# A change to a kernel

A Trainium2 kernel in raw Bass. Each change is traced through the code before it is run; then its result is given, and at the end why.

## The inputs

From the reference program:

~~~python
kernel_name = 'mk_flamingo_gated_d4_seqx_r8_2e169e'
~~~

The reference program's inputs, by name, type and shape:

~~~text
x: float32 [16, 56, 256]
ctx_2048: float32 [16, 1500, 256]
mask_BxSxS2_ff0: float32 [16, 56, 1500]
mask_1xSxS2_ff0: float32 [1, 56, 1500]
g_xattn: float32 [4]
g_ffn: float32 [4]
L0_ffn_w_gate_up: float32 [1408, 256]
L0_ffn_w_down: float32 [256, 704]
L1_xattn_Wq: float32 [256, 256]
L1_xattn_Wg: float32 [256, 256]
L1_xattn_bg: float32 [256]
L1_xattn_Wkv: float32 [512, 256]
L1_xattn_Wo: float32 [256, 256]
L1_ffn_ln1_w: float32 [256]
L1_ffn_ln2_w: float32 [256]
L1_ffn_Wq: float32 [256, 4096]
L1_ffn_Wk: float32 [256, 512]
L1_ffn_Wv: float32 [256, 512]
L1_ffn_Wo: float32 [4096, 256]
L1_ffn_Wr: float32 [256, 32]
L1_ffn_expert_bias: float32 [32]
L1_ffn_Wg: float32 [32, 256, 128]
L1_ffn_Wu: float32 [32, 256, 128]
L1_ffn_Wd: float32 [32, 128, 256]
L1_ffn_Wsg: float32 [256, 128]
L1_ffn_Wsu: float32 [256, 128]
L1_ffn_Wsd: float32 [128, 256]
L2_xattn_wq: float32 [256, 256]
L2_xattn_bq: float32 [256]
L2_xattn_wk: float32 [256, 256]
L2_xattn_bk: float32 [256]
L2_xattn_wv: float32 [256, 256]
L2_xattn_bv: float32 [256]
L2_xattn_wo: float32 [256, 256]
L2_xattn_bo: float32 [256]
L2_ffn_W_fc: float32 [1024, 256]
L2_ffn_W_proj: float32 [256, 1024]
L3_xattn_Wq: float32 [256, 2048]
L3_xattn_bq: float32 [2048]
L3_xattn_Wk: float32 [256, 512]
L3_xattn_bk: float32 [512]
L3_xattn_Wv: float32 [256, 512]
L3_xattn_bv: float32 [512]
L3_xattn_Wo: float32 [2048, 256]
L3_xattn_qn_w: float32 [128]
L3_xattn_kn_w: float32 [128]
L3_ffn_expert_bias: float32 [8]
L3_ffn_gate_w: float32 [8, 256]
L3_ffn_w1: float32 [8, 128, 256]
L3_ffn_w2: float32 [8, 256, 128]
L3_ffn_w3: float32 [8, 128, 256]
L3_ffn_sw1: float32 [128, 256]
L3_ffn_sw2: float32 [256, 128]
L3_ffn_sw3: float32 [128, 256]
~~~

## The kernel

This version passes the check below. Parts that the changes do not touch are left out, as marked.

~~~python
from contextlib import ExitStack
import numpy as np
import concourse.bass as bass
from concourse import mybir
F32 = mybir.dt.float32
BF16 = mybir.dt.bfloat16
ALU = mybir.AluOpType
ACT = mybir.ActivationFunctionType
AX = mybir.AxisListType
B, SQ, D, SK = 16, 56, 256, 1500
PAIRS = B // 2
SLOT = 64
KC = 125
NKC = SK // KC
THIRD = SK // 3
HEADS = 16
# ... lines 17 to 43 left out
class Stage:
    def __init__(self, nc, ctx, name, sems, kept=""):
        self.nc, self.ctx, self.name = nc, ctx, name
        self.sem = {}
        for s in (sems + " " + kept).split():
            self.sem[s] = ctx.enter_context(nc.semaphore(f"{name}_{s}"))
        self.nums = [self.sem[s].num for s in sems.split()]
        self.kept = [self.sem[s].num for s in kept.split()]
    def sb(self, name, shape, dt=F32):
        return self.ctx.enter_context(self.nc.sbuf_tensor(f"{self.name}_{name}", shape, dt))
    def ps(self, name, shape, dt=F32):
        return self.ctx.enter_context(self.nc.psum_tensor(f"{self.name}_{name}", shape, dt))
    def reset(self, nums=None):
        first = None
        nums = sorted(nums or self.nums)
        for n, after in zip(nums, nums[1:] + [None]):
            first = n if first is None else first
            if after != n + 1:
                self.nc.sync.sem_clear(range(first, n + 1))
                first = None
        self.nc.all_engine_barrier()
def tile_of(x, t):
    return x[:, bass.ds(t, 1), :].rearrange("p a n -> p (a n)")
def spread(col, shape):
    return col.unsqueeze(2).to_broadcast([col.shape[0], col.shape[1], shape])
def again(row, times):
    return row.unsqueeze(1).to_broadcast([row.shape[0], times, row.shape[1]])
class LayernormBuffers:
    def __init__(self, st):
        self.x, self.xn, self.xnT = st.sb("x", [128, D]), st.sb("xn", [128, D]), st.sb("xnT", [128, 2, 128])
        self.stats, self.mv = st.sb("stats", [128, 6]), st.sb("mv", [128, 2])
        self.var, self.rstd = st.sb("var", [128, 1]), st.sb("rstd", [128, 1])
def layernorm_vector(v, s, step, ln, x_tile, n=0):
    v.tensor_copy(ln.x[:, :], x_tile).then_inc(s["v"], 1)
    v.wait_ge(s["v"], step())
    v.bn_stats(ln.stats[:, :], ln.x[:, :]).then_inc(s["v"], 1)
    v.wait_ge(s["v"], step())
    v.bn_aggr(ln.mv[:, :], ln.stats[:, :]).then_inc(s["v"], 1)
    v.wait_ge(s["v"], step())
    v.tensor_scalar(ln.var[:, :], ln.mv[:, 1:2], 1e-5, None, ALU.add).then_inc(s["var_ready"], 1)
    v.wait_ge(s["rstd_ready"], n + 1)
    v.tensor_scalar(ln.xn[:, :], ln.x[:, :], ln.mv[:, 0:1], ln.rstd[:, 0:1],
                    ALU.subtract, ALU.mult).then_inc(s["xn_ready"], 1)
def layernorm_pool(g, s, ln, minus_half, n=0):
    g.wait_ge(s["var_ready"], n + 1)
    g.tensor_tensor(ln.rstd[:, :], ln.var[:, :], minus_half[:, 0:1], ALU.pow).then_inc(s["rstd_ready"], 1)
# ... lines 90 to 93 left out
    v.tensor_reduce(scale, src, AX.X, ALU.max, apply_absolute_value=True).then_inc(s["v"], 1)
# ... lines 95 to 104 left out
class Banks:
    def __init__(self, st, name, count):
        self.tiles = [st.ps(f"{name}{j}", [128, 512]) for j in range(count)]
        self.filled_sems = [st.sem[f"filled_{name}{j}"] for j in range(count)]
        self.copied_sems = [st.sem[f"copied_{name}{j}"] for j in range(count)]
        self.order = {}
    def number(self, *keys):
        for key in keys:
            assert key not in self.order, key
            self.order[key] = len(self.order)
    def where(self, key):
        return self.order[key] % len(self.tiles), self.order[key] // len(self.tiles)
    def take(self, pe, key):
        j, n = self.where(key)
        if n:
            pe.wait_ge(self.copied_sems[j], n)
        return self.tiles[j], self.filled_sems[j]
    def get(self, eng, key):
        j, n = self.where(key)
        eng.wait_ge(self.filled_sems[j], n + 1)
        return self.tiles[j], self.copied_sems[j]
    def filled(self, eng, key):
        j, n = self.where(key)
        eng.wait_ge(self.filled_sems[j], n + 1)
    def copied(self, eng, key):
        j, n = self.where(key)
        eng.wait_ge(self.copied_sems[j], n + 1)
def bank_sems(name, count):
    return " ".join(f"filled_{name}{j} copied_{name}{j}" for j in range(count))
ROUND_TILES = 2
RB = 2 * ROUND_TILES
def attention_plan(kind):
    if kind == 0:
        plan = [("L", 0), ("Q", 0)]
# ... lines 139 to 150 left out
        plan = [("L", 0), ("K", 0), ("Q", 0), ("V", (0, 0, 2)), ("Q2", 0), ("V", (0, 2, 4)), ("QT", 0), ("V", (0, 4, 6))]
    else:
        plan = [("L", 0), ("V", (0, 0, 4)), ("Q", 0), ("K", (0, 0)), ("QT", 0), ("K", (0, 1)), ("KT", (0, 0)), ("K", (0, 2)),
                ("KT", (0, 1)), ("V", (0, 4, 9)), ("KT", (0, 2)), ("V", (0, 9, 12))]
# ... lines 155 to 176 left out
def cross_attention(nc, core, kind, w, gate):
    KV, FULL, QW = 4, 512, HEADS * 128
    with ExitStack() as ctx:
        st = Stage(nc, ctx, f"xa{kind}",
                   "load padded scales_done stored v w_ready "
                   "var_ready rstd_ready xn_ready q_ready q_rows heads_ready squared summed norm_ready scaled "
                   "top_done neg_max exp_done recip p_ready weighed o_cut_done oT_ready added "
                   + bank_sems("s", 4) + " " + bank_sems("t", 3) + " " + bank_sems("o", 1),
                   kept="ctx_in0 ctx_in1 values_in0 values_in1 mask_in0 mask_in1")
        s = st.sem
        sb, tb, ob = Banks(st, "s", 4), Banks(st, "t", 3), Banks(st, "o", 1)
        c = core.consts
        ident = c[:, C_IDENT:C_IDENT + 128]
        ln = LayernormBuffers(st)
        ctxT = [st.sb(f"ctxT{i}", [128, 2, SK]) for i in range(2 if kind == 0 else 1)]
        mask = [st.sb(f"mask{i}", [128, SK]) for i in range(2 if kind == 2 else 1)]
        masked = [st.sb(f"masked{i}", [128, SK]) for i in range(2)]
        probs = [st.sb(f"probs{i}", [128, SK]) for i in range(2)]
        probsT = [st.sb(f"probsT{i}", [KC, NKC, 128]) for i in range(2 if kind == 3 else 4)]
        tops = [st.sb(f"tops{i}", [128, 3]) for i in range(2)]
        neg_max, sums, recip = (st.sb(n, [128, 8 * RB]) for n in ("neg_max", "sums", "recip"))
# ... lines 198 to 200 left out
            keysT = st.sb("keysT", [128, 2, SK])
            values = [st.sb("values", [KC, NKC, D])] * 2
# ... lines 203 to 205 left out
            outT = st.sb("outT", [128, 2, 128])
# ... lines 207 to 216 left out
            scale, inv = st.sb("scale", [128, 1]), st.sb("inv", [128, 1])
# ... lines 218 to 222 left out
            keysT = st.sb("keysT", [128, KV, SK])
            values = [st.sb("values", [KC, NKC, FULL])] * 2
            wq, wk, wv = st.sb("wq", [128, 2, QW]), st.sb("wk", [128, 2, FULL]), st.sb("wv", [128, 2, FULL])
            wo = st.sb("wo", [128, HEADS, D])
# ... lines 227 to 234 left out
            outT = st.sb("outT", [128, HEADS, 128])
        plan = attention_plan(kind)
        row_items, first_row = [], {}
        for op, at in plan if kind == 3 else []:
# ... lines 239 to 245 left out
        for op, at in plan:
# ... lines 247 to 471 left out
                    def turn(m):
                        pe.wait_ge(s["p_ready"], m + 1)
                        for q in range(3):
                            bank, filled = tb.take(pe, (m, q))
                            for i in range(4):
                                n = 4 * q + i
                                mm = pe.transpose(bank[0:KC, i * 128:(i + 1) * 128], probs[m % 2][:, n * KC:(n + 1) * KC], ident)
                            mm.then_inc(filled, 1)
# ... lines 480 to 773 left out
    v.tensor_reduce(scale, src, AX.X, ALU.max, apply_absolute_value=True).then_inc(s["v"], 1)
# ... lines 775 to 784 left out
def ffn_int8(nc, core, w, gate):
    INNER = 704
# ... lines 787 to 789 left out
    with ExitStack() as ctx:
        st = Stage(nc, ctx, "f0", "load stored scales_done v up_ints down_ints q_ready var_ready rstd_ready xn_ready "
                                  "gate_scaled silu_done hidden added " + bank_sems("s", 4) + " " + bank_sems("t", 2))
        s = st.sem
        sb, tb = Banks(st, "s", 4), Banks(st, "t", 2)
        ln = LayernormBuffers(st)
# ... lines 796 to 800 left out
        scale, inv = st.sb("scale", [128, 2]), st.sb("inv", [128, 2])
        work = st.sb("work", [128, INNER])
# ... lines 803 to 924 left out
def linear_attention(nc, core, w, gate):
    V0 = D
    HV = 129
    with ExitStack() as ctx:
        st = Stage(nc, ctx, "x1", "load v ones ctx_in var_ready rstd_ready xn_ready exp_q exp_g q_feature g_ready "
                                  "k_taken v_taken exp_k cut_k k_feature kv_done kv_cut att weighed gated added "
                   + bank_sems("s", 4) + " " + bank_sems("o", 2) + " " + bank_sems("t", 2))
        s = st.sem
        sb, ob, tb = Banks(st, "s", 4), Banks(st, "o", 2), Banks(st, "t", 2)
        c = core.consts
        ident = c[:, C_IDENT:C_IDENT + 128]
        ln = LayernormBuffers(st)
# ... lines 937 to 947 left out
        att = st.sb("att", [128, D])
# ... lines 949 to 1136 left out
def ffn_ternary(nc, core, w, gate):
    HID, GROUP = 1024, 64
    with ExitStack() as ctx:
        st = Stage(nc, ctx, "f2", "load v ints weights var_ready rstd_ready xn_ready relu hidden summed ms_ready "
                                  "h_rstd gate_ready added " + bank_sems("s", 4) + " " + bank_sems("t", 2))
        s = st.sem
        sb, tb = Banks(st, "s", 4), Banks(st, "t", 2)
        ident = core.consts[:, C_IDENT:C_IDENT + 128]
        ln = LayernormBuffers(st)
# ... lines 1146 to 1152 left out
        relu, hidden, junk = (st.sb(n, [128, HID]) for n in ("relu", "hidden", "junk"))
        hiddenT = st.sb("hiddenT", [128, HID // 128, 128])
        ms, rstd, gated = st.sb("ms", [128, 1]), st.sb("h_rstd", [128, 1]), st.sb("gated", [128, 1])
# ... lines 1156 to 1223 left out
        with nc.Fori(0, PAIRS) as t:
            with nc.Block() as block:
# ... lines 1226 to 1280 left out
                def _(g):
                    layernorm_pool(g, s, ln, core.minus_half)
                    g.wait_ge(s["ms_ready"], 1)
                    g.tensor_tensor(rstd[:, :], ms[:, :], core.minus_half[:, 0:1], ALU.pow).then_inc(s["h_rstd"], 1)
            st.reset()
TOKENS = B * SQ
TOK_TILE = 2 * SQ
class Router:
    def __init__(self, st, experts, k, bias, normalise):
        self.experts, self.k, self.bias, self.normalise = experts, k, bias, normalise
        self.wide = max(experts, 16)
        self.score, self.sel = st.sb("score", [128, experts]), st.sb("sel", [128, experts])
# ... lines 1293 to 1295 left out
        self.weights = st.sb("weights", [128, experts])
        self.weightsT = st.sb("weightsT", [experts, 128])
    def vector(self, v, s, step):
        n = self.experts
        v.tensor_scalar(self.score[:, :], self.score[:, :], 1.0, None, ALU.add).then_inc(s["v"], 1)
        v.wait_ge(s["v"], step())
        v.reciprocal(self.score[:, :], self.score[:, :]).then_inc(s["v"], 1)
        v.wait_ge(s["v"], step())
        v.tensor_tensor(self.biased[:, 0:n], self.score[:, :], self.bias[:, :], ALU.add).then_inc(s["v"], 1)
# ... lines 1305 to 1312 left out
            v.wait_ge(s["v"], step())
        v.match_replace(self.left[:, :], self.top[:, :], self.biased[:, :], 3.0e38).then_inc(s["v"], 1)
        v.wait_ge(s["v"], step())
        v.tensor_tensor(self.sel[:, :], self.left[:, 0:n], self.biased[:, 0:n], ALU.not_equal).then_inc(s["v"], 1)
        v.wait_ge(s["v"], step())
        if not self.normalise:
            v.tensor_tensor(self.weights[:, :], self.sel[:, :], self.score[:, :], ALU.mult).then_inc(s["routed"], 1)
            return
        v.tensor_tensor(self.sel[:, :], self.sel[:, :], self.score[:, :], ALU.mult).then_inc(s["v"], 1)
        v.wait_ge(s["v"], step())
        v.tensor_reduce(self.total[:, :], self.sel[:, :], AX.X, ALU.add).then_inc(s["v"], 1)
        v.wait_ge(s["v"], step())
# ... lines 1325 to 1362 stand in the diff
        probsT = [st.sb(f"probsT{i}", [128, 512]) for i in range(2)]
        outT = st.sb("outT", [128, NH, 2, SLOT])
        with nc.Block() as block:
            @block.sync
            def _(sy):
                for dst, src in ((wq, w["L1_ffn_Wq"]), (wo, w["L1_ffn_Wo"]), (wk, w["L1_ffn_Wk"]), (wv, w["L1_ffn_Wv"]),
                                 (wr, w["L1_ffn_Wr"])):
                    sy.dma_start(dst[:, :, :], src.rearrange("(k p) n -> p k n", p=128)).then_inc(s["load"], 16)
                sy.dma_start(bias_all[:, :], w["L1_ffn_expert_bias"].unsqueeze(0).to_broadcast([128, 32])).then_inc(s["load"], 16)
                sy.wait_ge(s["load"], 16 * 6)
            @block.vector
            def _(v):
# ... lines 1375 to 1576 stand in the diff
        st = Stage(nc, ctx, "f3a", "load v var_ready rstd_ready xn_ready tok_ready logit_exp routed stored " + bank_sems("t", 2))
        s = st.sem
        tb = Banks(st, "t", 2)
        ident = core.consts[:, C_IDENT:C_IDENT + 128]
        ln = LayernormBuffers(st)
        wr, bias_all = st.sb("wr", [128, 2, 8]), st.sb("bias_all", [128, 8])
        router = Router(st, 8, 2, bias_all, False)
        with nc.Block() as block:
            @block.sync
            def _(sy):
                sy.dma_start(wr[:, :, :], w["f3_gateT"].rearrange("(k p) n -> p k n", p=128)).then_inc(s["load"], 16)
# ... lines 1588 to 1590 left out
        tb.number("xnT", "logit", "wT")
        with nc.Fori(0, PAIRS) as t:
            with nc.Block() as block:
                @block.sync
                def _(sy):
                    tb.copied(sy, "wT")
                    store_weights(sy, s, t, router, w["f3_weights"])
                @block.tensor
                def _(pe):
                    pe.wait_ge(s["xn_ready"], 1)
                    bank, filled = tb.take(pe, "xnT")
                    transpose_pair(pe, bank, ln.xn, ident).then_inc(filled, 1)
                    tb.copied(pe, "xnT")
                    bank, filled = tb.take(pe, "logit")
                    for k in range(2):
                        mm = pe.matmul(bank[:, 0:8], ln.xnT[:, k, :], wr[:, k, :], start=(k == 0), stop=(k == 1))
                    mm.then_inc(filled, 1)
                    pe.wait_ge(s["routed"], 1)
                    bank, filled = tb.take(pe, "wT")
                    pe.transpose(bank[0:8, 0:128], router.weights[:, :], ident).then_inc(filled, 1)
                @block.vector
                def _(v):
                    step = Tally()
                    layernorm_vector(v, s, step, ln, tile_of(core.x, t))
                    tb.copied(v, "xnT")
                    for k in range(2):
                        v.tensor_copy(tokT[:, k, bass.ds(t, 1), :, :].rearrange("p a b q -> p (a b) q"),
# ... lines 1618 to 1632 left out
def experts(nc, core, name, gate, tokT, residual, wgu_dram, wd_dram, weights_dram, count, scale_gate):
    HALF = TOKENS // 2
    PER = 4
    with ExitStack() as ctx:
        st = Stage(nc, ctx, name, "load weights_in padded scaled_a scaled_b silu_done act_ready down_done summed drained "
                                  "turned added " + bank_sems("s", 4))
        s = st.sem
        sb = Banks(st, "s", 4)
        sums = [[st.ps(f"sum{o}{h}", [128, 512]) for h in range(2)] for o in range(2)]
        ident = core.consts[:, C_IDENT:C_IDENT + 128]
        wgu = [st.sb(f"wgu{i}", [128, 2, 2 * 128]) for i in range(PER)]
        wd = [st.sb(f"wd{i}", [128, D]) for i in range(PER)]
        weight = [st.sb(f"weight{i}", [128, TOKENS]) for i in range(PER)]
# ... lines 1646 to 1649 left out
        def columns(k, h):
            return tokT[:, k, 4 * h:4 * h + 4, :, :].rearrange("p t b q -> p (t b q)")
# ... lines 1652 to 1666 left out
            def take(pe, key):
                j, n = bank_of[key]
                if n:
                    pe.wait_ge(sb.copied_sems[j], n)
                return sb.tiles[j], sb.filled_sems[j]
            def get(eng, key):
                j, n = bank_of[key]
                eng.wait_ge(sb.filled_sems[j], n + 1)
                return sb.tiles[j], sb.copied_sems[j]
            def copied(eng, key):
                j, n = bank_of[key]
                eng.wait_ge(sb.copied_sems[j], n + 1)
# ... lines 1679 to 1805 left out
def transformer_moe(nc, core, w, gate):
    with ExitStack() as ctx:
        residual = ctx.enter_context(nc.sbuf_tensor("f1_residual", [128, PAIRS, D], F32))
        tokT = ctx.enter_context(nc.sbuf_tensor("f1_tokT", [128, 2, PAIRS, 2, SQ], F32))
        transformer_front(nc, core, w, residual, tokT)
        experts(nc, core, "f1b", gate, tokT, residual, w["f1_wgu"], w["f1_wd"], w["f1_weights"], 32, False)
def token_moe(nc, core, w, gate):
    with ExitStack() as ctx:
        tokT = ctx.enter_context(nc.sbuf_tensor("f3_tokT", [128, 2, PAIRS, 2, SQ], F32))
# ... lines 1815 to 1820 left out
class Core:
    def __init__(self, sb):
        self.x, self.consts = sb("x_all", [128, PAIRS, D]), sb("tables", [128, C_END])
        self.gates, self.columns = sb("tanh_gates", [128, 8]), sb("column_vectors", [128, N_COLUMNS])
        self.ident_bf, self.minus_half = sb("ident_bf", [128, 128], BF16), sb("minus_half", [128, 1])
    def column(self, name):
        at = 0
        for key, (_, n) in COLUMNS.items():
            if key == name:
                return self.columns[:, at:at + n]
            at += n
def program(nc, A, out, scratch, stages):
    with ExitStack() as ctx:
        def sb(name, shape, dt=F32):
            return ctx.enter_context(nc.sbuf_tensor(name, shape, dt))
        core = Core(sb)
# ... lines 1837 to 1883 left out
def _laid_out(inputs):
# ... lines 1885 to 1887 left out
    ctx = a.pop("ctx_2048")
# ... lines 1889 to 1909 left out
def kernel(**inputs):
# ... lines 1911 to 1914 left out
    A = {k: nc.dram_tensor(k, v.shape, mybir.dt.from_np(v.dtype), kind="ExternalInput").ap() for k, v in arrays.items()}
    scratch = {"f0_scales": nc.dram_tensor("f0_scales", (13 * 128,), F32, kind="Internal").ap(),
               "x2_scales": nc.dram_tensor("x2_scales", (2 * D,), F32, kind="Internal").ap(),
               "f1_weights": nc.dram_tensor("f1_weights", (32, B * SQ), F32, kind="Internal").ap(),
               "f3_weights": nc.dram_tensor("f3_weights", (8, B * SQ), F32, kind="Internal").ap()}
# ... lines 1920 to 1924 left out
~~~

## The check

Each version is built for the chip and then run in the instruction-level simulator with its race detector on. The run must end, and the outputs must be finite and agree with the reference within bounds. A version can fail by a data race, a semaphore race, a deadlock, NaN or inf, wrong values, a read of memory that it has not written, or a refusal by the build. The simulator fills memory that was never written with NaN and refuses most reads of bytes that still belong to an earlier tile.

## Change 1, to the kernel above

~~~diff
--- before.py
+++ after.py
@@ -1325,38 +1325,58 @@
         v.reciprocal(self.total[:, :], self.total[:, :]).then_inc(s["v"], 1)
         v.wait_ge(s["v"], step())
         v.tensor_scalar(self.weights[:, :], self.sel[:, :], self.total[:, 0:1], None, ALU.mult).then_inc(s["routed"], 1)
-def store_weights(sy, s, t, router, dram):
-    n = router.experts
+def store_weights(sy, s, t, router, dram, before=0):
     sy.dma_start(dram.rearrange("e (t b q) -> e t b q", b=2, q=SQ)[:, bass.ds(t, 1), :, :].rearrange("e a b q -> e (a b) q"),
                  router.weightsT[:, :].rearrange("e (b q) -> e b q", b=2)[:, :, 0:SQ]).then_inc(s["stored"], 16)
-    sy.wait_ge(s["stored"], 16)
+    sy.wait_ge(s["stored"], 16 * (before + 1))
+def front_plan(tiles):
+    plan = [("P", 0, 0), ("V", 0, 0)] + [("R", 0, i) for i in range(5)] + [("P", 1, 0)] + [("R", 0, i) for i in range(5, 9)]
+    for u in range(tiles):
+        ahead = [("V", u + 1, 0)] + [("R", u + 1, i) for i in range(9)] if u + 1 < tiles else []
+        behind = [("A", u - 1, i) for i in range(4)] if u else []
+        late = [(h, u - 1, 0) for h in ("H0", "H1", "H2", "H3")] if u else []
+        for i in range(4):
+            plan += [("S", u, i)] + ahead[:1] + behind[:1] + [("N", u, i - 1)] * (i > 0)
+            ahead, behind = ahead[1:], behind[1:]
+        plan += late[:1] + ahead[:1] + [("N", u, 3)]
+        ahead, late = ahead[1:], late[1:]
+        for n in range(8):
+            plan += [("T", u, n)] + ahead[:1] + late[:1] * (n % 2) + [("O", u, n - 1)] * (n > 0)
+            ahead, late = ahead[1:], late[1:] if n % 2 else late
+            if n == 4 and u + 2 < tiles:
+                plan += [("P", u + 2, 0)]
+        plan += [("O", u, 7)]
+    return plan + [("A", tiles - 1, i) for i in range(4)] + [(h, tiles - 1, 0) for h in ("H0", "H1", "H2", "H3")]
 def transformer_front(nc, core, w, residual, tokT):
-    NH, KV, HD = 32, 4, 128
+    NH, KV, HD, TILES = 32, 4, 128, 4
     GROUPS = 1 + NH // 4
     with ExitStack() as ctx:
-        st = Stage(nc, ctx, "f1a", "load made v var_ready rstd_ready xn_ready squared sq_ready ms_ready h_rstd h_ready hT_ready "
-                                   "cos_done turned_v turned_p rope masked exp_done p_ready routed logit_exp x2_ready tok_ready stored "
-                   + bank_sems("s", 4) + " " + bank_sems("t", 4))
+        st = Stage(nc, ctx, "f1a", "load made v var_ready rstd_ready xn_ready squared ms_ready h_rstd h_ready half_done "
+                                   "cos_done turned_v turned_p rope masked exp_done p_ready routed x2_ready tok_ready stored "
+                   + bank_sems("s", 4) + " " + bank_sems("t", 3) + " " + bank_sems("a", 1))
         s = st.sem
-        sb, tb = Banks(st, "s", 4), Banks(st, "t", 4)
+        sb, tb, ab = Banks(st, "s", 4), Banks(st, "t", 3), Banks(st, "a", 1)
         c = core.consts
         ident = c[:, C_IDENT:C_IDENT + 128]
         cos, sin = c[:, C_COS:C_COS + SLOT], c[:, C_SIN:C_SIN + SLOT]
         ln = LayernormBuffers(st)
+        normed = [st.sb(f"normed{i}", [128, D]) for i in range(3)]
         wq, wo = st.sb("wq", [128, 2, NH * HD]), st.sb("wo", [128, NH, D])
         wk, wv, wr = st.sb("wk", [128, 2, KV * HD]), st.sb("wv", [128, 2, KV * HD]), st.sb("wr", [128, 2, 32])
         bias_all = st.sb("bias_all", [128, 32])
         router = Router(st, 32, 8, bias_all, True)
         junk = st.sb("junk", [128, D])
         ms, rstd = st.sb("ms", [128, 1]), st.sb("h_rstd", [128, 1])
-        h_row, hT = st.sb("h_row", [128, D]), st.sb("hT", [128, 2, 128])
+        h_row = st.sb("h_row", [128, D])
+        in_T = [st.sb(f"in_T{i}", [128, 2, 128]) for i in range(2)]
+        out_T = st.sb("out_T", [128, 2, 128])
         x2 = st.sb("x2", [128, D])
         raw = [st.sb(f"raw{i}", [128, 4, 2, SLOT]) for i in range(2)]
         by_cos = st.sb("by_cos", [128, 4, 2, SLOT])
         by_sin = [st.sb(f"by_sin{i}", [128, 4, 2, SLOT]) for i in range(2)]
-        keysT = st.sb("keysT", [128, KV, 2, SLOT])
-        queriesT = st.sb("queriesT", [128, 2, NH, SLOT])
-        values = st.sb("values", [128, KV * HD])
+        keysT = [st.sb(f"keysT{i}", [128, KV, 2, SLOT]) for i in range(2)]
+        queriesT = [st.sb(f"queriesT{i}", [128, 2, NH, SLOT]) for i in range(2)]
+        values = [st.sb(f"values{i}", [128, KV * HD]) for i in range(2)]
         soft = [st.sb(f"soft{i}", [128, 8, SQ]) for i in range(2)]
         tops, sums = st.sb("tops", [128, 8]), st.sb("sums", [128, 8])
         probs = [st.sb(f"probs{b}", [128, 16, 2, SLOT]) for b in range(2)]
@@ -1375,202 +1395,279 @@
                 for tile in probs:
                     v.memset(tile[:, :, :, :], 0.0).then_inc(s["made"], 1)
         st.reset()
-        tb.number(("hT", 0))
-        sb.number("v", *[("rope", i) for i in range(GROUPS)])
-        for b in range(2):
-            sb.number(*[("s", b, u) for u in range(2)])
-            for g in range(KV):
-                tb.number(("pT", b, g), ("o", b, g))
-        tb.number("att", ("hT", 1), "logit", "wT")
-        with nc.Fori(0, PAIRS) as t:
+        plan = front_plan(TILES)
+        norms = {}
+        for op, u, n in plan:
+            if op in ("P", "H0"):
+                norms[op, u] = len(norms)
+            if op in ("P", "H1"):
+                tb.number(("hT", op, u))
+            if op == "V":
+                sb.number(("v", u))
+            if op == "R":
+                sb.number(("rope", u, n))
+            if op == "S":
+                sb.number(("s", u, n))
+            if op == "T":
+                tb.number(("pT", u, n))
+            if op == "O":
+                tb.number(("o", u, n))
+            if op == "A" and n == 0:
+                ab.number(("att", u))
+            if op == "H2":
+                tb.number(("logit", u))
+            if op == "H3":
+                tb.number(("wT", u))
+        with nc.Fori(0, PAIRS // TILES) as t:
             with nc.Block() as block:
                 @block.sync
                 def _(sy):
-                    tb.copied(sy, "wT")
-                    store_weights(sy, s, t, router, w["f1_weights"])
+                    for u in range(TILES):
+                        tb.copied(sy, ("wT", u))
+                        store_weights(sy, s, t * TILES + u, router, w["f1_weights"], u)
                 @block.tensor
                 def _(pe):
-                    def rows_to_columns(i):
-                        pe.wait_ge(s["h_ready"], i + 1)
-                        bank, filled = tb.take(pe, ("hT", i))
+                    def rows_to_columns(op, u):
+                        pe.wait_ge(s["h_ready"], norms["P" if op == "P" else "H0", u] + 1)
+                        bank, filled = tb.take(pe, ("hT", op, u))
                         transpose_pair(pe, bank, h_row, ident).then_inc(filled, 1)
-                        pe.wait_ge(s["hT_ready"], 2 * i + 1)
-                        tb.copied(pe, ("hT", i))
-                    rows_to_columns(0)
-                    bank, filled = sb.take(pe, "v")
-                    for k in range(2):
-                        mm = pe.matmul(bank[:, :], hT[:, k, :], wv[:, k, :], start=(k == 0), stop=(k == 1))
-                    mm.then_inc(filled, 1)
-                    for i in range(GROUPS):
-                        bank, filled = sb.take(pe, ("rope", i))
-                        for h in range(4):
-                            weight, at = (wk, h * HD) if i == 0 else (wq, (4 * (i - 1) + h) * HD)
+                    def columns_made(op, u):
+                        pe.wait_ge(s["half_done"], norms["P" if op == "P" else "H0", u] + 1)
+                        tb.copied(pe, ("hT", op, u))
+                    for op, u, n in plan:
+                        if op in ("P", "H1"):
+                            rows_to_columns(op, u)
+                        elif op == "V":
+                            columns_made("P", u)
+                            bank, filled = sb.take(pe, ("v", u))
                             for k in range(2):
-                                mm = pe.matmul(bank[:, h * 128:(h + 1) * 128], weight[:, k, at:at + HD], hT[:, k, :],
-                                               start=(k == 0), stop=(k == 1))
-                        mm.then_inc(filled, 1)
-                    pe.wait_ge(s["rope"], GROUPS)
-                    for b in range(2):
-                        for u in range(2):
-                            bank, filled = sb.take(pe, ("s", b, u))
+                                mm = pe.matmul(bank[:, :], in_T[u % 2][:, k, :], wv[:, k, :], start=(k == 0), stop=(k == 1))
+                            mm.then_inc(filled, 1)
+                        elif op == "R":
+                            bank, filled = sb.take(pe, ("rope", u, n))
+                            for h in range(4):
+                                weight, at = (wk, h * HD) if n == 0 else (wq, (4 * (n - 1) + h) * HD)
+                                for k in range(2):
+                                    mm = pe.matmul(bank[:, h * 128:(h + 1) * 128], weight[:, k, at:at + HD], in_T[u % 2][:, k, :],
+                                                   start=(k == 0), stop=(k == 1))
+                            mm.then_inc(filled, 1)
+                        elif op == "S":
+                            b = n // 2
+                            if n == 0:
+                                pe.wait_ge(s["rope"], GROUPS * (u + 1))
+                            bank, filled = sb.take(pe, ("s", u, n))
                             for j in range(8):
-                                i = 8 * u + j
-                                mm = pe.matmul(bank[:, j * SQ:(j + 1) * SQ], queriesT[:, b, 2 * i:2 * i + 2, :].rearrange("p h q -> p (h q)"),
-                                               keysT[:, i // 4, b, 0:SQ], start=True, stop=True)
+                                i = 8 * (n % 2) + j
+                                mm = pe.matmul(bank[:, j * SQ:(j + 1) * SQ],
+                                               queriesT[u % 2][:, b, 2 * i:2 * i + 2, :].rearrange("p h q -> p (h q)"),
+                                               keysT[u % 2][:, i // 4, b, 0:SQ], start=True, stop=True)
                             mm.then_inc(filled, 1)
-                    sb.copied(pe, "v")
-                    for b in range(2):
-                        for g in range(KV):
-                            if g % 2 == 0:
-                                pe.wait_ge(s["p_ready"], 2 * b + g // 2 + 1)
-                            bank, filled = tb.take(pe, ("pT", b, g))
+                        elif op == "T":
+                            if n % 2 == 0:
+                                pe.wait_ge(s["p_ready"], 4 * u + n // 2 + 1)
+                            bank, filled = tb.take(pe, ("pT", u, n))
                             for j in range(4):
                                 mm = pe.transpose(bank[:, j * 128:(j + 1) * 128],
-                                                  probs[b][:, 4 * g + j, :, :].rearrange("p b q -> p (b q)"), ident)
+                                                  probs[n // 4][:, 4 * (n % 4) + j, :, :].rearrange("p b q -> p (b q)"), ident)
                             mm.then_inc(filled, 1)
-                            tb.copied(pe, ("pT", b, g))
-                            bank, filled = tb.take(pe, ("o", b, g))
-                            pe.matmul(bank[:, :], values[:, g * HD:(g + 1) * HD], probsT[g % 2][:, :], start=True,
+                        elif op == "O":
+                            if n == 0:
+                                sb.copied(pe, ("v", u))
+                            tb.copied(pe, ("pT", u, n))
+                            bank, filled = tb.take(pe, ("o", u, n))
+                            pe.matmul(bank[:, :], values[u % 2][:, n % 4 * HD:(n % 4 + 1) * HD], probsT[n % 2][:, :], start=True,
                                       stop=True).then_inc(filled, 1)
-                    for g in range(2, 4):
-                        tb.copied(pe, ("o", 1, g))
-                    bank, filled = tb.take(pe, "att")
-                    for h in range(NH):
-                        mm = pe.matmul(bank[:, 0:D], outT[:, h, :, :].rearrange("p b q -> p (b q)"), wo[:, h, :], start=(h == 0), stop=(h == NH - 1))
-                    mm.then_inc(filled, 1)
-                    rows_to_columns(1)
-                    bank, filled = tb.take(pe, "logit")
-                    for k in range(2):
-                        mm = pe.matmul(bank[:, 0:32], hT[:, k, :], wr[:, k, :], start=(k == 0), stop=(k == 1))
-                    mm.then_inc(filled, 1)
-                    pe.wait_ge(s["routed"], 1)
-                    bank, filled = tb.take(pe, "wT")
-                    pe.transpose(bank[0:32, 0:128], router.weights[:, :], ident).then_inc(filled, 1)
+                        elif op == "A":
+                            if n == 0:
+                                for i in (5, 6, 7):
+                                    tb.copied(pe, ("o", u, i))
+                            bank, filled = ab.take(pe, ("att", u)) if n == 0 else (ab.tiles[0], ab.filled_sems[0])
+                            for h in range(8 * n, 8 * n + 8):
+                                mm = pe.matmul(bank[:, 0:D], outT[:, h, :, :].rearrange("p b q -> p (b q)"), wo[:, h, :],
+                                               start=(h == 0), stop=(h == NH - 1), skip_group_check=True)
+                            if n == 3:
+                                mm.then_inc(filled, 1)
+                        elif op == "H2":
+                            columns_made("H1", u)
+                            bank, filled = tb.take(pe, ("logit", u))
+                            for k in range(2):
+                                mm = pe.matmul(bank[:, 0:32], out_T[:, k, :], wr[:, k, :], start=(k == 0), stop=(k == 1))
+                            mm.then_inc(filled, 1)
+                        elif op == "H3":
+                            pe.wait_ge(s["routed"], u + 1)
+                            bank, filled = tb.take(pe, ("wT", u))
+                            pe.transpose(bank[0:32, 0:128], router.weights[:, :], ident).then_inc(filled, 1)
                 @block.vector
                 def _(v):
                     step = Tally()
-                    def rmsnorm(src, i):
+                    def rmsnorm(src, key):
+                        i = norms[key]
                         v.wait_ge(s["squared"], i + 1)
                         v.tensor_scalar(ms[:, :], ms[:, :], 1.0 / D, 1e-5, ALU.mult, ALU.add).then_inc(s["ms_ready"], 1)
                         v.wait_ge(s["h_rstd"], i + 1)
+                        if i:
+                            before = [k for k in norms if norms[k] == i - 1][0]
+                            tb.filled(v, ("hT", "P" if before[0] == "P" else "H1", before[1]))
                         v.tensor_scalar(h_row[:, :], src[:, :], rstd[:, 0:1], None, ALU.mult).then_inc(s["h_ready"], 1)
-                    layernorm_vector(v, s, step, ln, tile_of(core.x, t))
-                    rmsnorm(ln.xn, 0)
-                    for i in range(GROUPS):
-                        sb.copied(v, ("rope", i))
-                        src, turn = raw[i % 2], by_sin[i % 2]
-                        if i:
-                            v.wait_ge(s["rope"], i)
+                    def turn(u, i):
+                        r = GROUPS * u + i
+                        sb.copied(v, ("rope", u, i))
+                        src, turned = raw[i % 2 ^ u % 2], by_sin[i % 2 ^ u % 2]
+                        if r:
+                            v.wait_ge(s["rope"], r)
+                        if i == 0 and u >= 2:
+                            sb.filled(v, ("s", u - 2, 3))
                         v.tensor_tensor(by_cos[:, :, :, :].rearrange("p h b q -> p (h b) q"), src[:, :, :, :].rearrange(
                             "p h b q -> p (h b) q"), again(cos, 8), ALU.mult).then_inc(s["cos_done"], 1)
-                        v.tensor_tensor(turn[0:64, :, :, :].rearrange("p h b q -> p (h b) q"), src[64:128, :, :, :].rearrange(
+                        v.tensor_tensor(turned[0:64, :, :, :].rearrange("p h b q -> p (h b) q"), src[64:128, :, :, :].rearrange(
                             "p h b q -> p (h b) q"), again(sin[64:128, :], 8), ALU.mult).then_inc(s["turned_v"], 1)
-                        v.wait_ge(s["cos_done"], i + 1)
-                        v.wait_ge(s["turned_v"], i + 1)
-                        v.wait_ge(s["turned_p"], i + 1)
-                        dst = keysT[:, :, :, :] if i == 0 else queriesT[:, :, 4 * (i - 1):4 * i, :].rearrange("p b h q -> p h b q")
-                        v.tensor_tensor(dst, by_cos[:, :, :, :], turn[:, :, :, :], ALU.add).then_inc(s["rope"], 1)
-                    def mask_scores(n):
-                        b, u = n // 2, n % 2
+                        v.wait_ge(s["cos_done"], r + 1)
+                        v.wait_ge(s["turned_v"], r + 1)
+                        v.wait_ge(s["turned_p"], r + 1)
+                        dst = keysT[u % 2][:, :, :, :] if i == 0 else \
+                            queriesT[u % 2][:, :, 4 * (i - 1):4 * i, :].rearrange("p b h q -> p h b q")
+                        v.tensor_tensor(dst, by_cos[:, :, :, :], turned[:, :, :, :], ALU.add).then_inc(s["rope"], 1)
+                    def mask_scores(u, n):
                         work = soft[n % 2]
-                        bank, copied = sb.get(v, ("s", b, u))
+                        if 4 * u + n >= 2:
+                            v.wait_ge(s["p_ready"], 4 * u + n - 1)
+                        bank, copied = sb.get(v, ("s", u, n))
                         v.scalar_tensor_tensor(out=work[:, :, :], in0=bank[:, 0:8 * SQ].rearrange("p (j q) -> p j q", j=8),
                                                scalar=float(np.float32(1.0 / np.sqrt(np.float32(HD)))),
                                                in1=again(c[:, C_KEEP0:C_KEEP0 + SQ], 8), op0=ALU.mult,
                                                op1=ALU.mult).then_inc(copied, 1)
-                        sb.copied(v, ("s", b, u))
+                        sb.copied(v, ("s", u, n))
                         v.tensor_tensor(work[:, :, :], work[:, :, :], again(c[:, C_ADD1:C_ADD1 + SQ], 8), ALU.add).then_inc(s["v"], 1)
                         v.wait_ge(s["v"], step())
+                        if 4 * u + n:
+                            v.wait_ge(s["masked"], 4 * u + n)
                         v.tensor_reduce(tops[:, :], work[:, :, :], AX.X, ALU.max).then_inc(s["v"], 1)
                         v.wait_ge(s["v"], step())
                         v.tensor_tensor(work[:, :, :], work[:, :, :], spread(tops[:, :], SQ), ALU.subtract).then_inc(s["masked"], 1)
-                    def normalise(n):
-                        b, u = n // 2, n % 2
+                    def normalise(u, n):
                         work = soft[n % 2]
-                        v.wait_ge(s["exp_done"], n + 1)
-                        if n:
-                            v.wait_ge(s["p_ready"], n)
+                        v.wait_ge(s["exp_done"], 4 * u + n + 1)
+                        if 4 * u + n:
+                            v.wait_ge(s["p_ready"], 4 * u + n)
                         v.tensor_reduce(sums[:, :], work[:, :, :], AX.X, ALU.add).then_inc(s["v"], 1)
                         v.wait_ge(s["v"], step())
                         v.reciprocal(sums[:, :], sums[:, :]).then_inc(s["v"], 1)
                         v.wait_ge(s["v"], step())
-                        v.tensor_tensor(probs[b][:, 8 * u:8 * u + 8, b, 0:SQ], work[:, :, :], spread(sums[:, :], SQ),
+                        b, at = n // 2, n % 2 * 8
+                        if u:
+                            for i in (2 * n, 2 * n + 1):
+                                tb.filled(v, ("pT", u - 1, i))
+                        v.tensor_tensor(probs[b][:, at:at + 8, b, 0:SQ], work[:, :, :], spread(sums[:, :], SQ),
                                         ALU.mult).then_inc(s["p_ready"], 1)
-                    for n in range(4):
-                        if n >= 2:
-                            v.wait_ge(s["p_ready"], n - 1)
-                        mask_scores(n)
-                        if n:
-                            normalise(n - 1)
-                    normalise(3)
-                    bank, copied = tb.get(v, "att")
-                    v.tensor_tensor(x2[:, :], bank[:, 0:D], ln.xn[:, :], ALU.add).then_inc(copied, 1)
-                    tb.copied(v, "att")
-                    v.tensor_copy(tile_of(residual, t), x2[:, :]).then_inc(s["x2_ready"], 1)
-                    rmsnorm(x2, 1)
-                    tb.copied(v, ("hT", 1))
-                    v.wait_ge(s["hT_ready"], 3)
-                    for k in range(2):
-                        v.tensor_copy(tokT[:, k, bass.ds(t, 1), :, :].rearrange("p a b q -> p (a b) q"),
-                                      hT[:, k, :].rearrange("p (b q) -> p b q", b=2)[:, :, 0:SQ]).then_inc(s["tok_ready"], 1)
-                    v.wait_ge(s["logit_exp"], 1)
-                    router.vector(v, s, step)
+                    for op, u, n in plan:
+                        if op == "P":
+                            layernorm_vector(v, s, step, ln, tile_of(core.x, t * TILES + u), u)
+                            v.wait_ge(s["xn_ready"], u + 1)
+                            v.tensor_copy(normed[u % 3][:, :], ln.xn[:, :]).then_inc(s["v"], 1)
+                            v.wait_ge(s["v"], step())
+                            rmsnorm(ln.xn, (op, u))
+                        elif op == "R":
+                            turn(u, n)
+                        elif op == "S":
+                            mask_scores(u, n)
+                        elif op == "N":
+                            normalise(u, n)
+                        elif op == "H0":
+                            bank, copied = ab.get(v, ("att", u))
+                            v.tensor_tensor(x2[:, :], bank[:, 0:D], normed[u % 3][:, :], ALU.add).then_inc(copied, 1)
+                            ab.copied(v, ("att", u))
+                            v.tensor_copy(tile_of(residual, t * TILES + u), x2[:, :]).then_inc(s["x2_ready"], 1)
+                            rmsnorm(x2, (op, u))
+                        elif op == "H1":
+                            v.wait_ge(s["half_done"], norms["H0", u] + 1)
+                            tb.copied(v, ("hT", "H1", u))
+                            for k in range(2):
+                                v.tensor_copy(tokT[:, k, bass.ds(t * TILES + u, 1), :, :].rearrange("p a b q -> p (a b) q"),
+                                              out_T[:, k, :].rearrange("p (b q) -> p b q", b=2)[:, :, 0:SQ]).then_inc(s["tok_ready"], 1)
+                        elif op == "H2":
+                            tb.copied(v, ("logit", u))
+                            if u:
+                                tb.filled(v, ("wT", u - 1))
+                            router.vector(v, s, step)
                 @block.scalar
                 def _(a):
-                    def columns(i, weight):
-                        bank, copied = tb.get(a, ("hT", i))
-                        a.activation(hT[:, 0, :], bank[:, 0:128], ACT.Copy, scale=weight[:, 0:1]).then_inc(s["hT_ready"], 1)
-                        a.activation(hT[:, 1, :], bank[:, 128:256], ACT.Copy, scale=weight[:, 1:2]).then_inc(copied, 1)
-                        a.wait_ge(s["hT_ready"], 2 * i + 1)
-                        tb.copied(a, ("hT", i))
-                        a.sem_inc(s["hT_ready"], 1)
-                    a.wait_ge(s["xn_ready"], 1)
-                    a.activation(junk[:, :], ln.xn[:, :], ACT.Square, accum_out=ms[:, 0:1]).then_inc(s["squared"], 1)
-                    columns(0, core.column("f1_ln1"))
-                    bank, copied = sb.get(a, "v")
-                    a.activation(values[:, :], bank[:, :], ACT.Copy).then_inc(copied, 1)
-                    for i in range(GROUPS):
-                        bank, copied = sb.get(a, ("rope", i))
-                        if i >= 2:
-                            a.wait_ge(s["rope"], i - 1)
-                        a.activation(raw[i % 2][:, :, :, :].rearrange("p h b q -> p (h b q)"), bank[:, :], ACT.Copy).then_inc(copied, 1)
-                    for n in range(4):
-                        a.wait_ge(s["masked"], n + 1)
-                        a.activation(soft[n % 2][:, :, :], soft[n % 2][:, :, :], ACT.Exp).then_inc(s["exp_done"], 1)
-                    for b in range(2):
-                        for g in range(KV):
-                            bank, copied = tb.get(a, ("pT", b, g))
-                            n = 4 * b + g
-                            if n >= 2:
-                                tb.filled(a, ("o", (n - 2) // 4, (n - 2) % 4))
-                            a.activation(probsT[g % 2][:, :], bank[:, :], ACT.Copy).then_inc(copied, 1)
-                            bank, copied = tb.get(a, ("o", b, g))
+                    def columns(op, u, weight, dst):
+                        bank, copied = tb.get(a, ("hT", op, u))
+                        a.activation(dst[:, 0, :], bank[:, 0:128], ACT.Copy, scale=weight[:, 0:1]).then_inc(s["half_done"], 1)
+                        a.activation(dst[:, 1, :], bank[:, 128:256], ACT.Copy, scale=weight[:, 1:2]).then_inc(copied, 1)
+                    for op, u, n in plan:
+                        if op == "P":
+                            a.wait_ge(s["xn_ready"], u + 1)
+                            if norms[op, u]:
+                                a.wait_ge(s["h_rstd"], norms[op, u])
+                            a.activation(junk[:, :], ln.xn[:, :], ACT.Square, accum_out=ms[:, 0:1]).then_inc(s["squared"], 1)
+                            if u >= 2:
+                                sb.filled(a, ("rope", u - 2, GROUPS - 1))
+                            columns(op, u, core.column("f1_ln1"), in_T[u % 2])
+                        elif op == "V":
+                            bank, copied = sb.get(a, ("v", u))
+                            if u >= 2:
+                                tb.filled(a, ("o", u - 2, 7))
+                            a.activation(values[u % 2][:, :], bank[:, :], ACT.Copy).then_inc(copied, 1)
+                        elif op == "R":
+                            bank, copied = sb.get(a, ("rope", u, n))
+                            r = GROUPS * u + n
+                            if r >= 2:
+                                a.wait_ge(s["rope"], r - 1)
+                            a.activation(raw[n % 2 ^ u % 2][:, :, :, :].rearrange("p h b q -> p (h b q)"), bank[:, :],
+                                         ACT.Copy).then_inc(copied, 1)
+                        elif op == "S":
+                            a.wait_ge(s["masked"], 4 * u + n + 1)
+                            a.activation(soft[n % 2][:, :, :], soft[n % 2][:, :, :], ACT.Exp).then_inc(s["exp_done"], 1)
+                        elif op == "T":
+                            bank, copied = tb.get(a, ("pT", u, n))
+                            if (u, n) >= (0, 2):
+                                tb.filled(a, ("o", u, n - 2) if n >= 2 else ("o", u - 1, n + 6))
+                            a.activation(probsT[n % 2][:, :], bank[:, :], ACT.Copy).then_inc(copied, 1)
+                        elif op == "O":
+                            bank, copied = tb.get(a, ("o", u, n))
+                            if n == 0 and u:
+                                ab.filled(a, ("att", u - 1))
+                            b, g = n // 4, n % 4
                             a.activation(outT[:, 8 * g:8 * g + 8, b, :], bank[:, :].rearrange("p (h q) -> p h q", h=8),
                                          ACT.Copy).then_inc(copied, 1)
-                    tb.copied(a, "att")
-                    a.activation(junk[:, :], x2[:, :], ACT.Square, accum_out=ms[:, 0:1]).then_inc(s["squared"], 1)
-                    columns(1, core.column("f1_ln2"))
-                    bank, copied = tb.get(a, "logit")
-                    a.activation(router.score[:, :], bank[:, 0:32], ACT.Exp, scale=-1.0).then_inc(copied, 1)
-                    tb.copied(a, "logit")
-                    a.sem_inc(s["logit_exp"], 1)
-                    bank, copied = tb.get(a, "wT")
-                    a.activation(router.weightsT[:, :], bank[0:32, 0:128], ACT.Copy).then_inc(copied, 1)
+                        elif op == "H0":
+                            ab.copied(a, ("att", u))
+                            a.wait_ge(s["h_rstd"], norms[op, u])
+                            a.activation(junk[:, :], x2[:, :], ACT.Square, accum_out=ms[:, 0:1]).then_inc(s["squared"], 1)
+                        elif op == "H1":
+                            if u:
+                                tb.filled(a, ("logit", u - 1))
+                                a.wait_ge(s["tok_ready"], 2 * u)
+                            columns(op, u, core.column("f1_ln2"), out_T)
+                        elif op == "H2":
+                            bank, copied = tb.get(a, ("logit", u))
+                            if u:
+                                a.wait_ge(s["routed"], u)
+                            a.activation(router.score[:, :], bank[:, 0:32], ACT.Exp, scale=-1.0).then_inc(copied, 1)
+                        elif op == "H3":
+                            bank, copied = tb.get(a, ("wT", u))
+                            if u:
+                                a.wait_ge(s["stored"], 16 * u)
+                            a.activation(router.weightsT[:, :], bank[0:32, 0:128], ACT.Copy).then_inc(copied, 1)
                 @block.gpsimd
                 def _(g):
-                    def inverse_root(i):
-                        g.wait_ge(s["ms_ready"], i + 1)
-                        g.tensor_tensor(rstd[:, :], ms[:, :], core.minus_half[:, 0:1], ALU.pow).then_inc(s["h_rstd"], 1)
-                    layernorm_pool(g, s, ln, core.minus_half)
-                    inverse_root(0)
-                    for i in range(GROUPS):
-                        sb.copied(g, ("rope", i))
-                        if i >= 2:
-                            g.wait_ge(s["rope"], i - 1)
-                        g.tensor_tensor(by_sin[i % 2][64:128, :, :, :].rearrange("p h b q -> p (h b) q"),
-                                        raw[i % 2][0:64, :, :, :].rearrange("p h b q -> p (h b) q"),
-                                        again(sin[0:64, :], 8), ALU.mult).then_inc(s["turned_p"], 1)
-                    inverse_root(1)
+                    for op, u, n in plan:
+                        if op == "P":
+                            layernorm_pool(g, s, ln, core.minus_half, u)
+                        if op in ("P", "H0"):
+                            g.wait_ge(s["ms_ready"], norms[op, u] + 1)
+                            if norms[op, u]:
+                                g.wait_ge(s["h_ready"], norms[op, u])
+                            g.tensor_tensor(rstd[:, :], ms[:, :], core.minus_half[:, 0:1], ALU.pow).then_inc(s["h_rstd"], 1)
+                        elif op == "R":
+                            r, j = GROUPS * u + n, n % 2 ^ u % 2
+                            sb.copied(g, ("rope", u, n))
+                            if r >= 2:
+                                g.wait_ge(s["rope"], r - 1)
+                            g.tensor_tensor(by_sin[j][64:128, :, :, :].rearrange("p h b q -> p (h b) q"),
+                                            raw[j][0:64, :, :, :].rearrange("p h b q -> p (h b) q"),
+                                            again(sin[0:64, :], 8), ALU.mult).then_inc(s["turned_p"], 1)
             st.reset()
 def router_front(nc, core, w, tokT):
     with ExitStack() as ctx:
~~~

### Trace

1. Hunks.
- `store_weights` waits `16 * (before + 1)` on `stored`.
- `front_plan` interleaves four tiles.
- Semaphores: `half_done` is added; `sq_ready`, `hT_ready` and `logit_exp` go. Banks become s×4, t×3, a×1.
- New SBUF: `normed`×3, `in_T`×2, `out_T`, second copies of `keysT`, `queriesT` and `values`; `hT` goes.
- Banks are numbered from the plan; `Fori(0, 2)`.
- All five engine bodies walk the plan with per-tile counts.

2. PSUM: 4+3+1 = 8 banks, as before.

3. SBUF, bytes per partition.
- Old front: wq 32768, wo 32768, wk 4096, wv 4096, wr 256, bias 128, ln 3112, junk/h_row/x2 3072, hT 1024, raw 4096, by_cos 2048, by_sin 4096, keysT 2048, queriesT 16384, values 2048, soft 3584, tops/sums 64, probs 16384, probsT 4096, outT 16384. Sum 152552.
- Growth: normed 3072, in_T and out_T net 2048, keysT 2048, queriesT 16384, values 2048 = 25600. Sum 178152.
- Outside: residual 8192, tokT 7168, x_all 8192, ident_bf 256, gates 32, minus_half 4 = 23844. Total 201996.
- The Trainium skill, "SBUF — State Buffer", gives about 208 KiB usable, 212992 bytes. That leaves about 11 KB for the router tiles (under 2 KB as printed), `tables` and `column_vectors`. `C_END` and `N_COLUMNS` are left out, so the total cannot be finished.

4. The plan by hand.
- Prologue: P0 V0 R0.0-4 P1 R0.5-8.
- u=0: S0.0 V1 S0.1 R1.0 N0.0 S0.2 R1.1 N0.1 S0.3 R1.2 N0.2 R1.3 N0.3 T0 R1.4 T1 R1.5 O0 T2 R1.6 O1 T3 R1.7 O2 T4 R1.8 O3 P2 T5 O4 T6 O5 T7 O6 O7.
- u=1: S1.0 V2 A0.0 S1.1 R2.0 A0.1 N1.0 S1.2 R2.1 A0.2 N1.1 S1.3 R2.2 A0.3 N1.2 H0(0) R2.3 N1.3 T0 R2.4 T1 R2.5 H1(0) O0 T2 R2.6 O1 T3 R2.7 H2(0) O2 T4 R2.8 O3 P3 T5 H3(0) O4 T6 O5 T7 O6 O7.
- `ahead, late = ahead[1:], late[1:] if n % 2 else late` puts the conditional on `late` only, as the sequence assumes.
- `norms`: P0=0, P1=1, P2=2, H0(0)=3, P3=4, H0(1)=5, H0(2)=6, H0(3)=7.
- Each H1(u) precedes the next P, so `half_done` and the `hT` transposes rise in norm order and `norms[...] + 1` names the right event.

5. `raw` and `by_sin` slot `i % 2 ^ u % 2` parses as `(i%2)^(u%2)`, the parity of r = 9u+i: R0.8 slot 0, R1.0 slot 1, R1.8 slot 1, R2.0 slot 0. Scalar and pool wait `rope` ≥ r−1, the add of r−2. `by_cos` waits `rope` ≥ r. The slot reuse holds. `keysT`/`queriesT[u % 2]` wait `sb.filled(v, ("s", u - 2, 3))` at i=0.

6. Who orders the scalar writes into `junk`, now issued up to eight times per trip? The Square of norm i waits `h_rstd` ≥ i, which follows `ms_ready`, which follows `squared` of i−1. That chain orders `junk` and `ms` alike. Pool's `rstd` write waits `h_ready` ≥ i. Vector's `h_row` write waits `tb.filled` of the previous `hT`.

7. Layernorm buffers across P. Vector P1 rewrites `ln.x` after having waited `xn_ready` ≥ 1 in P0. `ln.xn` was read by scalar Square (vector waited `squared`), by the `normed` copy (`step()`), and by the `h_row` tensor_scalar of P0, which increments `h_ready`. Does vector know `h_ready`? At R0.0 it waits `sb.copied(("rope",0,0))`, behind PE's `h_ready` wait, so yes; P2 and P3 likewise follow a turn of the previous tile. `ln.rstd` is rewritten after `var_ready` of the next P, issued after the `xn_ready` wait.

8. `normed[u % 3]`: P3 overwrites slot 0 after H0(0), whose read completes at `ab.copied(v, ("att", 0))`. H0(1..3) read slots 1, 2, 0, written by P1, P2, P3.

9. `x2` at H0(1): earlier readers are the Square (waited `squared`), the `h_row` write and `v.tensor_copy(tile_of(residual, ...), x2[:, :]).then_inc(s["x2_ready"], 1)`. The `h_row` read is known through `half_done` at H1(0). Who waits `x2_ready`? No printed line does. The residual copy of H0(0) is a vector read, and the next write `v.tensor_tensor(x2[:, :], bank[:, 0:D], normed...)` is a vector write a whole tile later. In the old code the barrier in `st.reset()` lay between them; now none does. Between the two, vector waits on increments of its own later instructions (`s["v"]` steps, `ms_ready` through `h_rstd`). The Trainium skill, "PSUM — Partial Sum Buffer", calls the vector queue strict FIFO, but states in-order completion only for matmuls. Whether those later waits cover the earlier copy is not settled by any line: this write-after-read has no semaphore naming the read. It stays open as a risk, softened by dozens of waited vector instructions in between.

10. `outT`. O(u,0) waits `ab.filled(a, ("att", u - 1))`. A(u,0) waits copies of o5, o6, o7. In u=0 the t order is pT0=2, pT1=3, o0=4, pT2=5, o1=6, pT3=7, o2=8, pT4=9, o3=10, hT P2=11, pT5=12, o4=13, pT6=14, o5=15, pT7=16, o6=17, o7=18. Banks: o0, o3, o4 in 1; o1, o5, o7 in 0; o2, o6 in 2. PE took bank 1 for pT7 after `copied` of o4, which covers o0, o3 and o4; the counts on banks 0 and 2 cover the rest. In any tile only o5..o7 lie within three numbers of the end, so earlier ones were waited by a `take`.

11. `att` accumulates in its own bank across four items; `start` only at h=0, and no other matmul touches that bank. `ab.take` waits `copied` ≥ u. `skip_group_check` is a new argument whose handling is not printed.

12. Counters with two incrementers: `copied_s` comes from scalar and vector, but each fill waits the previous copy, so the counts are serial. `stored`: each DMA is waited before the next; scalar H3 waits `16 * u` before rewriting `weightsT`.

13. Softmax buffers. `soft` waits `p_ready` ≥ 4u+n−1, `tops` waits `masked`, `sums` waits `p_ready`. N(u,n) writes `probs[n//2]` groups 8(n%2).., read by T 2n and 2n+1 of u−1, both waited. `probsT[n % 2]` waits o(n−2), or o(u−1, n+6). O0 reads `values[u % 2]` after `sb.copied(("v", u))`.

14. Router. Scalar rewrites `score` after `routed` ≥ u; `weights` waits `filled wT(u-1)`. `out_T` waits `logit` filled and `tok_ready` ≥ 2u. Router scratch reuse follows `tb.copied(v, ("logit", u))`, behind that `routed` wait.

15. Deadlock? Every engine walks one order. Within P: vector, pool and scalar chain to `h_ready`, PE transposes, scalar `columns`; the vector wait on the previous `hT` names an earlier item (H1(0) before P3). In S, scalar waits vector's `masked`, which waits an earlier N: S0.2 needs `p_ready` 1 from N0.0, earlier in the plan. `take` waits copies from items earlier in the plan. No wait points forward.

16. Weighing. No certain fault is found. The open points are the unnamed read of `x2` in step 9 (a possible race report) and the unfinished space total in step 3. The riskiest closed access is the `outT` read at A(u,0), held by `for i in (5, 6, 7): tb.copied(pe, ("o", u, i))`. The forecast is a pass, with a data race on `x2` the main alternative.

Verdict before the run: it passes the check (chance of passing: 57 in 100).

### Result

The version failed with a data race.

~~~text
RaceCondition: Serialization hazard (Pool instruction with Q7 core 4 writing SBUF partitions 64-79 then Pool instruction with Q7 core 0 writing SBUF partitions 64-79): the earlier instruction is Pool instruction #388 and engine Pool is only synchronized with Pool instructions through #387 when the current instruction issues; two Q7 cores both reading, or both writing, the same 16 SBUF partitions at the same time can corrupt data and hang the Pool engine (seen on trn2 hardware). Make the Pool engine wait for the earlier instruction's completion before it issues the current one.
Earlier instruction:
I-5909 :  PL TensorTensor wait:S[f1a_h_ready]>=3 out=[dt.float32@f1a_h_rstd_set:[[1, 128], [1, 1]]] in=[dt.float32@f1a_ms_set:[[1, 128], [1, 1]], dt.float32@minus_half_set:[[1, 128], [1, 1]]] op=AluOpType.pow  update:S[f1a_h_rstd]++1
Current instruction:
I-5912 :  PL TensorTensor wait:S[f1a_rope]>=20 out=[dt.float32@f1a_by_sin1_set+32768:[[512, 64], [1, 512]]] in=[dt.float32@f1a_raw1_set:[[512, 64], [1, 512]], dt.float32@tables_set+632:[[696, 64], [0, 8], [1, 64]]] op=AluOpType.mult  update:S[f1a_turned_p]++1
~~~

## Trying a fix

The earlier line is Pool's pow into `rstd`, waiting `h_ready` >= 3: norm 3, H0(0). It starts at partition 0, so core 4 writes partitions 64-79. The current line waits `rope` >= 20, so r = 21: R2.3, writing `by_sin[1]` from partition 64, where core 0 writes 64-79. The plan has H0(0) directly before R2.3, but H1(0), where PE waits that norm's `h_ready`, comes later. Hence `sb.copied(g, ("rope", u, n))` does not cover the pow. The change's `plan += late[:1] + ahead[:1] + [("N", u, 3)]` set this off; H0(1) before R3.3 repeats it. After each P, PE waits `h_ready` before the next R. Pool must wait its own `h_rstd` through norm i; placing the wait after the shared pow mends both places.

~~~diff
--- before.py
+++ after.py
@@ -1661,4 +1661,5 @@
                                 g.wait_ge(s["h_ready"], norms[op, u])
                             g.tensor_tensor(rstd[:, :], ms[:, :], core.minus_half[:, 0:1], ALU.pow).then_inc(s["h_rstd"], 1)
+                            g.wait_ge(s["h_rstd"], norms[op, u] + 1)
                         elif op == "R":
                             r, j = GROUPS * u + n, n % 2 ^ u % 2
~~~

Pool's pow i makes increment i+1 of `h_rstd`, so the wait counts exactly that pow before any `by_sin` write. It depends only on an instruction already issued, so it adds no cycle, and no buffer or semaphore is added. In the other direction, vector waits `turned_p` for every earlier R before it raises `var_ready` or `ms_ready`. The main doubt is a later fault hidden by this one, with the reuse of `x2` the chief suspect; a pass is likely. Chance of passing: 85 in 100.

The patched version passed the check.

The run confirms that the wait on `h_rstd` orders both H0(0) before R2.3 and H0(1) before R3.3; the patched version was not run on a chip. The patch cures the fault. After each P the same wait only repeats order that PE's `h_ready` wait already gave. The feared fault on `x2` did not show.

## Why change 1 failed

The rule comes from the message: two Q7 cores must not both write, or both read, the same 16 partitions at once, even in different tensors. The Trainium skill, "GPSIMD Engine Reference", says consecutive Pool instructions are no barrier between cores.

Before the change, `sb.copied(g, ("rope", i))` implied `h_ready`, hence `h_rstd`, and `inverse_root(1)` came after every `turned_p`. The message reports corruption and hangs on trn2 hardware, so a chip is at risk too.

The trace in hindsight. No step looked at neighbours on the Pool engine. Step 6 closed the `pow` with "Pool's `rstd` write waits `h_ready` ≥ i", and step 5 closed the rope product with "The slot reuse holds". Both checked hazards per tensor and left the order of Pool instructions on different tensors unexamined. Step 4 already listed `H0(0) R2.3` side by side.

Step 16 named `x2` as the main alternative. The patched version leaves those lines unchanged and still waits nowhere on `x2_ready` in the printed code, yet it passed, so the checker accepts them; that settles nothing about the chip.

The space total left open in step 3 was no obstacle: the build fits. Its list of tiles omits `ms` and `h_rstd` (8 bytes). Step 1 is wrong that all five engine bodies walk the plan: the sync body loops `for u in range(TILES)`, and only the other four walk it. Neither slip bears on the race.

To carry over. When a change reorders or interleaves GpSimd work, list the Pool instructions that no wait keeps apart. Where two of them start at different partitions, so that different cores would both write, or both read, the same 16 partitions, a wait which covers the earlier one's completion or an explicit drain must lie between them, even if they touch different tensors.
